# A change to a kernel

A Trainium2 kernel in raw Bass. Each change is traced through the code before it is run; then its result is given, and at the end why.

## The inputs

From the reference program:

~~~python
kernel_name = 'mk_sandwich_d2_jaxref_r8_55eb37'
~~~

The reference program's inputs, by name, type and shape:

~~~text
L0_attn_x: float32 [2, 1024, 256]
L0_attn_wq: float32 [256, 256]
L0_attn_wk: float32 [256, 64]
L0_attn_wv: float32 [256, 64]
L0_attn_wo: float32 [256, 256]
L0_ffn_W_fc: float32 [1024, 256]
L0_ffn_W_proj: float32 [256, 1024]
L1_attn_W_in: float32 [256, 1216]
L1_attn_W_out: float32 [512, 256]
L1_attn_dt_bias: float32 [64]
L1_attn_A_log: float32 [64]
L1_attn_D_param: float32 [64]
L1_attn_B_bias: float32 [64, 64]
L1_attn_C_bias: float32 [64, 64]
L1_attn_rope_freqs: float32 [64, 32]
L1_attn_norm_w: float32 [512]
L1_ffn_factors: float32 [8, 256, 256]
L1_ffn_bias: float32 [256]
~~~

## The kernel

This version passes the check below. Parts that the changes do not touch are left out, as marked.

~~~python
from contextlib import ExitStack
import numpy as np
import concourse.bass as bass
from concourse import mybir
F32 = mybir.dt.float32
BF16 = mybir.dt.bfloat16
I32 = mybir.dt.int32
ALU = mybir.AluOpType
ACT = mybir.ActivationFunctionType
AX = mybir.AxisListType.X
P = 128
BLOCKS = 4
ARENA = 43392
C = 256
KC = C // P
EPS_LN = 1e-5
# ... lines 17 to 21 left out
MAX_BANKS = (0, 1, 5)
EPS_FF = float(np.finfo(np.float32).eps)
HID, GROUP = 1024, 64
HK = HID // P
HEADS, HD, NS = 64, 8, 64
DI = HEADS * HD
ROT = NS // 2
EPS_SS = 1e-6
Q = 64
PAIRS = HEADS // 2
ROUND = 1.5 * 2.0 ** 23
RANK = 8
# ... lines 34 to 70 left out
        self.region, self.used = region, 0
    def take(self, *shape, dt=F32, parts=P):
        n = int(np.prod(shape))
        words = n if dt == F32 else (n + 1) // 2
        flat = self.region[0:parts, self.used:self.used + words]
        self.used += words
        if dt != F32:
            flat = flat.bitcast(dt)
        assert self.used <= self.region.shape[1], self.used
        if len(shape) == 1:
            return flat
        names = "abcdef"[:len(shape)]
        return flat.rearrange(f"p ({' '.join(names)}) -> p {' '.join(names)}", **dict(zip(names, shape)))
def build(nc, x, wq, wk, wv, wo, w_fc, w_proj, w_in, w_out, dt_bias, a_log, d_param, b_bias, c_bias, freqs, norm_w,
          factors, bias, ident_d, cos_d, sin_d, masks_d, reset_d, pick_d, spread_d, steps_d, heads_d, out):
    NB, T, _ = x.shape
    NT = T // P
# ... lines 88 to 91 left out
    with ctx:
        def sb(name, shape, dt=F32):
            return ctx.enter_context(nc.sbuf_tensor(name, shape, dt))
        def sem(name):
            return ctx.enter_context(nc.semaphore(name))
        PS = ctx.enter_context(nc.psum_tensor("PS", [P, 8, 512], F32))
        def psb(bank, n=1):
# ... lines 99 to 108 left out
        w_in_s = sb("w_in_s", [P, KC, 2 * DI + 3 * NS])
        w_out_s = sb("w_out_s", [P, DI // P, C])
        nw_s = sb("nw_s", [P, DI // P])
        fsum = sb("fsum", [P, KC, C])
        bias_s = sb("bias_s", [P, C])
# ... lines 114 to 119 left out
        X = sb("X", [P, NT, C])
        S = sb("S", [P, NT, C])
        XN = S
        XT = sb("XT", [P, KC, T])
        bst = sb("bst", [P, NT, 6])
        mv = sb("mv", [P, NT, 2])
        var = sb("var", [P, 2 * NT])
        rs0 = sb("rs0", [P, 2 * NT])
        nwt = sb("nwt", [P, 2, 2 * NT])
        rstd = sb("rstd", [P, 2 * NT])
        seed = sb("seed", [P, 2 * NT], I32)
        coef = sb("coef", [P, NT])
        mcoef = sb("mcoef", [P, 4, NT])
        carried = sb("carried", [P, NT])
        region = sb("region", [P, ARENA])
        sbl = sb
        arena = Arena(region)
# ... lines 137 to 163 left out
        AG = sb("AG", [P, C])
        AL = sb("AL", [P, C])
        AG2 = sb("AG2", [P, C])
        ATT = sb("ATT", [P, KC, P])
        attention_used = arena.used
        arena = Arena(region)
        hT = arena.take(HK, T)
# ... lines 171 to 184 stand in the diff
        ones_b = arena.take(T, dt=BF16)
        steps_f = arena.take(T)[0:112]
        heads_f = arena.take(4 * P)
        assert arena.used <= attention_used
        arena.used = attention_used
        XF = arena.take(NT, C)
        arena.used = attention_used
        TW = arena.take(2, 2048)
# ... lines 193 to 198 left out
        ternary_used = arena.used
        setup_used = attention_used + 4096
        arena = Arena(region)
        XS = arena.take(NT, DI)
        XV = arena.take(4, T)
        XW = arena.take(NT, DI)
# ... lines 205 to 225 left out
        prep_used = arena.used
        arena.used = shared
# ... lines 228 to 238 left out
        MT = S[:].rearrange("p t c -> p (t c)").rearrange("p (r t) -> p r t", r=2)
        arena.used = max(arena.used, setup_used, prep_used)
# ... lines 241 to 247 stand in the diff
        small_at = arena.used
        NFZ = arena.take(PAIRS, P, dt=BF16)
# ... lines 250 to 252 left out
        loop_used = arena.used
        arena.used = small_at
        masks_f = arena.take(2 * P + H0 * WIN)
        bb = arena.take(2, 2, NS, parts=PAIRS)
# ... lines 257 to 261 left out
        assert arena.used <= small_at + PAIRS * P // 2, arena.used - small_at
        arena.used = shared
        SZ = arena.take(2, DI)
        GT = arena.take(2, DI // P, P)
        GQ = arena.take(DI)
# ... lines 267 to 269 left out
        s_w = sem("weights_loaded")
# ... lines 271 to 273 left out
        s_x = sem("x_loaded")
        s_xn = sem("xn_ready")
        s_xtp = sem("xn_transposed")
        s_xt = sem("xt_ready")
# ... lines 278 to 305 left out
        s_wo = sem("wo_done")
        s_s = sem("block_out_ready")
# ... lines 308 to 311 left out
        s_sq = sem("gated_squares_ready")
        s_rp = sem("row_params_ready")
        s_na = sem("decay_rates_ready")
        s_fs = sem("factor_sum_ready")
# ... lines 316 to 318 left out
        s_wts = sem("ternary_stored")
        s_w1 = sem("ff_weights_loaded")
# ... lines 321 to 326 left out
        s_qs = sem("mean_squares_ready")
# ... lines 328 to 330 left out
        s_in = sem("in_proj_ready")
        s_inc = sem("in_proj_copied")
# ... lines 333 to 356 left out
        s_fz = sem("turn_weights_loaded")
        s_fzz = sem("turn_weights_zeroed")
        s_kw = sem("loop_constants_loaded")
        s_kc = sem("loop_constants_ready")
# ... lines 361 to 365 left out
        s_nz = sem("negative_turn_weights_ready")
# ... lines 367 to 389 left out
        s_gtc = sem("gated_t_copied")
# ... lines 391 to 393 left out
        s_fac = sem("factors_loaded")
        s_xf = sem("x_moved")
        block = ctx.enter_context(nc.Block())
        NLOAD = 13
# ... lines 398 to 403 left out
        def _(sp):
            row = lambda v, n: v.rearrange("(o n) -> o n", o=1).to_broadcast([P, n])
            xv = lambda b: x[b:b + 1].rearrange("o (t p) c -> p (o t) c", p=P)
            sp.dma_start(X[:], xv(0)).then_inc(s_x, 16)
# ... lines 408 to 413 left out
            ):
                sp.dma_start(dst, src, allow_slow_non_contiguous=True).then_inc(s_first, 16)
# ... lines 416 to 426 left out
            ):
                sp.dma_start(dst, src, allow_slow_non_contiguous=True).then_inc(s_w, 16)
            sp.dma_start(TW[:, 0].rearrange("p (k n) -> p k n", k=HK), w_fc.rearrange("(k p) n -> p k n", p=P)).then_inc(s_wt, 16)
            sp.dma_start(TW[:, 1].rearrange("p (k n) -> p k n", k=KC), w_proj.rearrange("(k p) n -> p k n", p=P)).then_inc(s_wt, 16)
            def loop_constants():
# ... lines 432 to 439 left out
                for k in range(4):
                    for q in range(3):
                        r = 32 * q + 8 * k
                        sp.dma_start(FZ[r:r + 8].rearrange("r (i k) c -> r k i c", k=4)[:, k], rates[k, q]).then_inc(s_fz, 16)
                sp.dma_start(parts_d[:, 3, :], ones_b).then_inc(s_fz, 16)
            for b in range(NB):
# ... lines 446 to 450 left out
                if b == 0:
# ... lines 452 to 463 stand in the diff
                sp.dma_start(parts_d[:, 0:3, :], LP).then_inc(s_lps, 16)
                sp.wait_ge(s_lps, (b + 1) * 16)
                sp.wait_ge(s_fz, 13 * 16)
                cum = parts_d[0:HEADS].rearrange("(i q) a t -> (q a) i t", q=8)
                low = parts_d[HEADS:].rearrange("(i q) a t -> (q a) i t", q=8)
                for lo, hi, done in ((0, 1, s_mv0), (1, PAIRS // 4, s_mv)):
                    for q in range(3):
                        sp.dma_start(MV[32 * q:32 * q + 32, lo:hi], cum[:, lo:hi]).then_inc(done, 16)
                    sp.dma_start(MV[96:128, lo:hi], low[:, lo:hi]).then_inc(done, 16)
# ... lines 473 to 493 left out
                slots(LAST, True)
# ... lines 495 to 500 stand in the diff
        @block.gpsimd
        def _(pool):
# ... lines 503 to 505 left out
            def loop_constants():
                pool.wait_ge(s_qxt, NT)
                pool.wait_ge(s_w, 16 * NLOAD)
                nc.gpsimd.memset(FZ, 0.0)
# ... lines 510 to 592 left out
            for b in range(NB):
# ... lines 594 to 604 left out
                if b > 0:
                    pool.wait_ge(s_x, (b + 1) * 16)
                    nc.gpsimd.tensor_tensor(X[:], XF, onesc[:].unsqueeze(2).to_broadcast([P, NT, C]), ALU.mult)
                    pool.drain().then_inc(s_xf, 1)
                for i in range(NT):
# ... lines 610 to 617 left out
                    ):
                        src = part[:, r, H0:20, :].unsqueeze(2)
# ... lines 620 to 627 left out
                for half in range(2):
                    for k in range(1, HK):
                        pool.wait_ge(s_hq, b * 16 + half * HK + k + 1)
                        nc.gpsimd.tensor_tensor(HQ[:, 0], HQ[:, 0], HQ[:, k], ALU.add)
# ... lines 632 to 636 left out
                nc.gpsimd.tensor_tensor(LS[64:128], LS[64:128], LQ[64:128, 0], ALU.subtract)
# ... lines 638 to 640 left out
                nc.gpsimd.tensor_tensor(LQ[64:128, 2], LS[64:128], LQ[64:128, 1], ALU.subtract).then_inc(s_lq, 1)
                def slots(it):
                    for k in range(4):
                        n, r = it * 4 + k, k % 2
                        pool.wait_ge(s_pm, at(b, n))
                        nc.gpsimd.tensor_tensor(PB1[:, r], PB1[:, r], PB2, ALU.add).then_inc(s_bb, 1)
                slots(0)
                with pool.Fori(1, LAST) as it:
                    slots(it)
# ... lines 650 to 657 stand in the diff
            act.wait_ge(s_first, 16 * NFIRST)
            nc.scalar.copy(identb[:], ident[:])
            nc.scalar.copy(masks[:], masks_f)
            nc.scalar.mul(nident[:], ident[:], -1.0).then_inc(s_wb, 1)
            def late_constants():
# ... lines 663 to 667 left out
                nc.scalar.copy(heads, heads_f.rearrange("p (k c) -> p k c", k=4)).then_inc(s_kc, 1)
                act.drain()
                act.wait_ge(s_fz, 13 * 16)
                dst = [w1T.rearrange("p k h -> p (k h)"), w2T.rearrange("p k c -> p (k c)")]
                for u in range(8):
                    act.wait_ge(s_wtp, u + 1)
                    nc.scalar.copy(dst[u // 4][:, (u % 4) * 512:(u % 4 + 1) * 512], PS[:, u % 4, :]).then_inc(s_wtc, 1)
                act.wait_ge(s_wtc, 8)
                act.dma_start(w1T_d, dst[0]).then_inc(s_wts, 16)
                act.dma_start(w2T_d, dst[1]).then_inc(s_wts, 16)
                nc.scalar.activation(rate[64:128], alog[64:128], ACT.Exp)
                act.drain()
                nc.scalar.mul(rate[64:128], rate[64:128], -1.0).then_inc(s_na, 1)
            for b in range(NB):
                transposed_input(b, 0)
                act.wait_ge(s_one, b + 1)
                for i in range(NT + 2):
# ... lines 685 to 693 left out
                    if 0 < i <= NT:
# ... lines 695 to 698 left out
                        dst = qx[:, :, 0:3, :]
                        nc.scalar.copy(dst, SP1[:, n % 2, 0:H0, :].unsqueeze(2).to_broadcast(list(dst.shape))).then_inc(s_qxq, 1)
# ... lines 701 to 712 left out
                for step in plan:
# ... lines 714 to 719 left out
                    elif kind == "local2":
                        act.wait_ge(s_slu, b * NT + i + 1)
                        nc.scalar.activation(PLE[:], PL[:], ACT.Exp).then_inc(s_ple, 1)
                    elif kind == "local3":
# ... lines 724 to 726 left out
                    elif kind == "rows":
# ... lines 728 to 730 left out
                    elif kind == "flush":
# ... lines 732 to 734 left out
                    elif kind == "out2":
                        act.wait_ge(s_att, b * NT + i + 1)
                        nc.scalar.mul(ATT[:], PS[:, 6, 0:KC * P].rearrange("p (k t) -> p k t", k=KC), 0.5).then_inc(s_atc, 1)
                    elif kind == "out3":
                        act.wait_ge(s_wo, b * NT + i + 1)
# ... lines 740 to 746 stand in the diff
                        u = half * HK + k
                        if k < HK:
# ... lines 749 to 751 left out
                        if k > 0:
                            act.wait_ge(s_hh, b * 16 + u)
# ... lines 754 to 759 stand in the diff
                        nc.scalar.copy(YF[:, c], PS[:, 5 + c, :]).then_inc(s_yfc, 1)
                    act.wait_ge(s_wts, 32 * half)
                    for j in range(2):
# ... lines 763 to 772 stand in the diff
                    act.wait_ge(s_ix, b * NT + i + 1)
                    nc.scalar.copy(XS[:, i, :], PS[:, i % 4, :]).then_inc(s_xc, 1)
# ... lines 775 to 783 left out
                nc.scalar.activation(LN[64:128], PS[64:128, 4:6, :].rearrange("p k t -> p (k t)"), ACT.Ln,
                                     scale=float(NS) ** -0.5).then_inc(s_ln, 1)
# ... lines 786 to 857 left out
                for i in range(NT + 2):
# ... lines 859 to 862 left out
                    if 0 < i <= NT:
# ... lines 864 to 866 left out
                        nc.scalar.activation(GQ, XS[:, n, :], ACT.Square, accum_out=gs[:, n:n + 1]).then_inc(s_sq, 1)
                        act.wait_ge(s_gt, b * NT + n + 1)
                        act.wait_ge(s_so, b * NT + max(n - 1, 0))
                        nc.scalar.copy(GT[:, n % 2], PS[:, 2 + n % 2, :].rearrange("p (k t) -> p k t", k=4)).then_inc(s_gtc, 1)
                    if i > 1:
                        n = i - 2
                        act.wait_ge(s_so, b * NT + n + 1)
                        nc.scalar.copy(S[:, n, :], PS[:, 4 + n % 2, 0:C]).then_inc(s_s, 1)
# ... lines 875 to 891 stand in the diff
                nc.vector.tensor_scalar(rs0[:, w].bitcast(I32), seed[:, w], -1, 0x5F3759DF, ALU.mult, ALU.add)
                dve.drain()
                for step in range(3):
                    nc.vector.tensor_tensor(nwt[:, 0, w], rs0[:, w], rs0[:, w], ALU.mult)
                    dve.drain()
                    nc.vector.tensor_tensor(nwt[:, 0, w], nwt[:, 0, w], nwt[:, 1, w], ALU.mult)
                    dve.drain()
# ... lines 899 to 933 stand in the diff
                    dve.wait_ge(s_qk, b * NT + i + 1)
# ... lines 935 to 943 left out
                    nc.vector.tensor_tensor(RA[:], RA[:], RB[:], ALU.add)
# ... lines 945 to 947 left out
                    nc.vector.tensor_tensor(RB[:], RA[:], SP1[:, r], ALU.subtract)
# ... lines 949 to 951 left out
                    nc.vector.tensor_tensor(SP3[:, r], RB[:], SP2[:, r], ALU.subtract)
                    dve.drain().then_inc(s_spl, 1)
                p = 0
                for step in plan:
                    kind, i = step[:2]
                    if kind == "max":
                        _, _, h, nh, k0, nk = step
                        dve.wait_ge(s_sm, b * npieces + p + 1)
                        src = PS[:, MAX_BANKS[p % 3], 0:nh * nk * P].rearrange("p (h k) -> p h k", h=nh)
                        nc.vector.reduce_max(MB[:, h:h + nh, k0 // 4], src, AX).then_inc(s_smu, 1)
                        p += 1
                    elif kind == "local1":
# ... lines 964 to 967 left out
                        nc.vector.tensor_tensor(PL[:].rearrange("p (h k) -> p h k", h=H0), sl,
                                                ML[:].unsqueeze(2).to_broadcast([P, H0, WIN]), ALU.subtract).then_inc(s_slu, 1)
                    elif kind == "local2":
# ... lines 971 to 973 left out
                    elif kind == "split":
# ... lines 975 to 983 left out
                        nc.vector.scalar_tensor_tensor(NR[:], top, -1.0, MX[:, 0, :], ALU.mult, ALU.subtract)
                        dve.drain()
                        nc.vector.tensor_copy(MX[:, 1, :], NR[:])
                        dve.drain()
# ... lines 988 to 997 stand in the diff
                        for n, o in enumerate((og, ol)):
# ... lines 999 to 1003 left out
                                                                   g=G0).unsqueeze(3).to_broadcast([P, G0, HPG, D0]), ALU.mult)
# ... lines 1005 to 1028 stand in the diff
                nc.vector.tensor_tensor(BSQ, BCD[:, :, 0:2 * NS], BCD[:, :, 0:2 * NS], ALU.mult)
                dve.drain()
                nc.vector.tensor_reduce(var[:, 0:2 * NT], BSQ.rearrange("p t (w n) -> p (t w) n", w=2), AX, ALU.add)
                dve.drain()
                nc.vector.tensor_scalar(var[:, 0:2 * NT], var[:, 0:2 * NT], 1.0 / NS, EPS_SS, ALU.mult, ALU.add)
                dve.wait_ge(s_lg, b + 1)
# ... lines 1035 to 1041 stand in the diff
                dve.drain()
                nc.vector.tensor_scalar(LH, CUM, rate[:], None, ALU.mult)
# ... lines 1044 to 1046 left out
                nc.vector.tensor_tensor(LS[64:128], LH[64:128], LN[64:128], ALU.subtract)
                dve.drain()
                nc.vector.tensor_tensor(WH[64:128].rearrange("h (k s) -> h k s", s=Q),
                                        lh[:, :, Q - 1:Q].to_broadcast([HEADS, T // Q, Q]), ls, ALU.subtract).then_inc(s_lh, 1)
# ... lines 1051 to 1053 left out
                nc.vector.tensor_tensor(LRES, LH, LP[:, 0], ALU.subtract)
# ... lines 1055 to 1060 left out
                nc.vector.tensor_tensor(LP[:, 2], LRES, LP[:, 1], ALU.subtract).then_inc(s_lp, 1)
# ... lines 1062 to 1070 left out
                def products(n, k):
# ... lines 1072 to 1080 left out
                    nc.vector.scalar_tensor_tensor(PC2, XV[:, 3], g(3), T2[:, k % 2], ALU.add, ALU.mult).then_inc(s_pm, 1)
                def rotated_c(n, k):
                    dve.wait_ge(s_pm, at(b, n))
                    nc.vector.tensor_tensor(PC1[:, k % 2], PC1[:, k % 2], PC2, ALU.add).then_inc(s_bc, 1)
                def mixing(n, k):
# ... lines 1086 to 1092 left out
                    nc.vector.tensor_tensor_scan(SS[:, k % 2].rearrange("p e k -> p (e k)"),
                                                 DEC[:, k % 2].rearrange("p e k -> p (e k)"),
                                                 PS[:, 5, 15:271], 0.0, ALU.mult, ALU.add).then_inc(s_ss, 1)
                def pair_outputs(n):
# ... lines 1097 to 1104 left out
                    nc.vector.tensor_tensor(YT, YT, y[:, 1], ALU.add)
                    dve.drain()
                    nc.vector.tensor_tensor(own, own, YT, ALU.add).then_inc(s_yd, 2)
# ... lines 1108 to 1120 left out
                mixing(PAIRS - 1, 3)
                pair_outputs(PAIRS - 2)
# ... lines 1123 to 1142 stand in the diff
                dve.drain()
                for i in range(NT):
                    last = nc.vector.tensor_scalar(X[:, i, :], X[:, i, :], carried[:, i:i + 1], None, ALU.subtract)
                last.then_inc(s_res, 1)
                dve.drain()
        @block.tensor
        def _(pe):
            mm = nc.tensor.matmul
# ... lines 1151 to 1153 left out
            def late_constants():
# ... lines 1155 to 1161 left out
                for u in range(8):
                    if u >= 4:
                        pe.wait_ge(s_wtc, u - 3)
                    for q in range(4):
                        if u < 4:
                            k, h = u // 2, (u % 2) * 4 + q
                            src = TW[:, 0, h * C + k * P:h * C + (k + 1) * P]
                        else:
                            h, k = (u - 4) * 2 + q // 2, q % 2
# ... lines 1171 to 1184 stand in the diff
                    if i < NT:
                        bank = PS[:, 4 + i % 2, :]
                        pe.wait_ge(s_qk, b * NT + max(i - 1, 0))
                        for k in range(KC):
                            mm(bank[:, 0:384], XT[:, k, i * P:(i + 1) * P], wqkv[:, k, :], start=k == 0, stop=k == KC - 1)
                        if i == 0:
                            for row, n, t0 in ((0, 32, 0), (32, 32, 16), (64, 64, 48)):
                                for k in range(KC):
                                    last = mm(bank[row:row + n, 384:448], XT[:, k, t0:t0 + n], wqkv[:, k, 320:384],
                                              start=k == 0, stop=k == KC - 1)
                        else:
                            for k in range(KC):
                                last = mm(bank[:, 384:448], XT[:, k, i * P - 16:i * P + 112], wqkv[:, k, 320:384],
                                          start=k == 0, stop=k == KC - 1)
                        last.then_inc(s_qkv, 1)
                    if i >= 2:
                        n = i - 2
                        pe.wait_ge(s_w, 16 * NLOAD)
# ... lines 1203 to 1221 left out
                for step in plan:
# ... lines 1223 to 1247 left out
                    elif kind == "local3":
                        pe.wait_ge(s_w, 16 * NLOAD)
                        pe.wait_ge(s_plt, b * NT + i + 1)
                        pe.wait_ge(s_s, b * BLOCKS * NT + max(i - 1, 0))
# ... lines 1252 to 1261 left out
                    elif kind == "rows":
                        pe.wait_ge(s_w, 16 * NLOAD)
# ... lines 1264 to 1283 left out
                    elif kind == "out1":
# ... lines 1285 to 1289 left out
                        pe.wait_ge(s_s, b * BLOCKS * NT + i)
# ... lines 1291 to 1295 left out
                    elif kind == "out2":
                        pe.wait_ge(s_at, b * NT + i + 1)
                        for k in range(KC):
                            last = nc.tensor.transpose(PS[:, 6, k * P:(k + 1) * P], AG2[:, k * P:(k + 1) * P], ident[:])
                        last.then_inc(s_att, 1)
                    elif kind == "out3":
                        pe.wait_ge(s_atc, b * NT + i + 1)
                        for k in range(KC):
                            last = mm(PS[:, 7, 0:C], ATT[:, k, :], wo_s[:, k, :], start=k == 0, stop=k == KC - 1)
# ... lines 1305 to 1311 stand in the diff
                else:
                    pe.wait_ge(s_w1, b * 32)
                s0 = b * BLOCKS * NT + NT
                for half in range(2):
                    for k in range(HK):
                        u = half * HK + k
                        pe.wait_ge(s_rl, b * 16 + max(u - 3, 0))
                        for c in range(KC):
# ... lines 1320 to 1325 stand in the diff
                        for k in range(HK):
                            last = mm(PS[:, 5 + c, :], w2T[:, k, c * P:(c + 1) * P],
                                      hT[:, k, half * 512:(half + 1) * 512], start=k == 0, stop=k == HK - 1)
                        last.then_inc(s_yf, 1)
                    pe.wait_ge(s_hs, b * 2 + half + 1)
                    for i in range(half * 4, half * 4 + 4):
                        last = mm(PS[:, 4, i:i + 1], HQ[:, 0, (i % 4) * P:(i % 4 + 1) * P], onesc[:], start=True, stop=True)
                    last.then_inc(s_qs, 1)
                    pe.wait_ge(s_yfc, b * 4 + half * 2 + 2)
                    for j in range(2):
                        for i in range(2):
                            for c in range(KC):
# ... lines 1338 to 1350 stand in the diff
                    if i > 3:
                        pe.wait_ge(s_xc, b * NT + i - 3)
                    for c in range(KC):
# ... lines 1354 to 1361 stand in the diff
                    last = tr(PS[:, 4 + i // 4, (i % 4) * P:(i % 4 + 1) * P],
                              DT[:, i].rearrange("p c h -> p (c h)"), ident[:])
                last.then_inc(s_dtt, 1)
                for i in range(3, NT):
                    project_x(i)
                pe.wait_ge(s_xc, (b + 1) * NT)
                pe.wait_ge(s_bd, b + 1)
                for i in range(NT):
                    pe.wait_ge(s_xv, b * NT + max(i - 1, 0))
                    for k in range(4):
                        v = BN[:, i].rearrange("p (w i two) -> p w two i", w=2, two=2)[:, k // 2, k % 2]
                        for q in range(4):
                            last = mm(PS[32 * q:32 * q + 32, 6 + i % 2, k * P:(k + 1) * P], v,
# ... lines 1375 to 1377 left out
                pe.wait_ge(s_w, 16 * NLOAD)
                pe.wait_ge(s_eh, b + 1)
                for k, src in ((1, ELH), (2, WH)):
# ... lines 1381 to 1417 left out
                def gram(n, k, half):
                    r = k % 2
                    if half == 0:
                        pe.wait_ge(s_w, 16 * NLOAD)
# ... lines 1422 to 1432 left out
                def chunk_sums(n, k):
# ... lines 1434 to 1437 left out
                    for i in range(NT):
                        for h in range(2):
                            w = 2 if i < NT - 1 else 1
                            to = PS[64 * h:64 * h + 64, 5, 16:272].rearrange("p (e k) -> p e k", k=16)
# ... lines 1442 to 1462 left out
                def turn_outputs(n, k):
# ... lines 1464 to 1467 left out
                    for q in range(4):
                        o = q % 2
                        for c in range(2):
                            k = q // 2 * 2 + c
                            to = PS[64 * o:64 * o + 64, 7, k * P:(k + 1) * P].rearrange("p (g r e) -> p g r e", g=4, r=2)
# ... lines 1473 to 1494 left out
                pe.wait_ge(s_nz, b + 1)
                pe.wait_ge(s_fz, 13 * 16)
                pe.wait_ge(s_fzz, 2)
                pe.wait_ge(s_kc, 1)
# ... lines 1499 to 1511 left out
                for i in range(NT + 2):
                    if i < NT:
                        pe.wait_ge(s_sz, b * NT + max(i - 1, 0))
                        for c in range(KC):
                            last = mm(PS[:, i % 2, :], XT[:, c, i * P:(i + 1) * P], w_in_s[:, c, 0:DI],
                                      start=c == 0, stop=c == KC - 1)
                        last.then_inc(s_zp, 1)
                    if 0 < i <= NT:
                        n = i - 1
                        pe.wait_ge(s_gg, b * NT + n + 1)
                        pe.wait_ge(s_gtc, b * NT + max(n - 1, 0))
# ... lines 1523 to 1525 left out
                    if i > 1:
                        n = i - 2
                        pe.wait_ge(s_gtc, b * NT + n + 1)
                        pe.wait_ge(s_s, b * BLOCKS * NT + 2 * NT + max(n - 1, 0))
# ... lines 1530 to 1540 stand in the diff
    inv_freq = (1.0 / 10000.0 ** (np.arange(0, D0, 2, dtype=np.float32) / D0)).astype(np.float32)
    angles = t[:, None] * np.concatenate([inv_freq, inv_freq])[None, :]
# ... lines 1543 to 1586 left out
~~~

## The check

Each version is built for the chip and then run in the instruction-level simulator with its race detector on. The run must end, and the outputs must be finite and agree with the reference within bounds. A version can fail by a data race, a semaphore race, a deadlock, NaN or inf, wrong values, a read of memory that it has not written, or a refusal by the build. The simulator fills memory that was never written with NaN and refuses most reads of bytes that still belong to an earlier tile.

## Change 1, to the kernel above

~~~diff
--- before.py
+++ after.py
@@ -171,14 +171,18 @@
         HQ = arena.take(HK, 512)
         RL = arena.take(2, 512)
         YF = arena.take(KC, 512)
+        fac = arena.take(KC, RANK, C)
+        arena.used = attention_used + 2 * 2048
         w1T = arena.take(KC, HID)
         w2T = arena.take(HK, C)
-        fac = arena.take(KC, RANK, C)
+        weights_used = arena.used
         w1T_d = nc.dram_tensor("w1T_scratch", (P, KC * HID), F32, kind="Internal").ap()
         w2T_d = nc.dram_tensor("w2T_scratch", (P, HK * C), F32, kind="Internal").ap()
         onesc = sbl("onesc", [P, 1])
         touch = sbl("touch", [P, 1])
         gs = sbl("gs", [P, NT])
+        mvx = sbl("mvx", [P, NT, 2])
+        rsx = sbl("rsx", [P, NT])
         arena = Arena(region)
         arena.used = spare_at
         FE = arena.take(3, 8, P, dt=BF16, parts=PAIRS)
@@ -241,7 +245,7 @@
         DEC = arena.take(2, 16, 16)
         UI = arena.take(4, 2, 2, HD, NT)
         US = arena.take(2, NT, 2, 2, HD, 2)
-        assert ternary_used <= arena.used, (ternary_used, arena.used)
+        assert max(ternary_used, weights_used) <= arena.used, (ternary_used, arena.used)
         NL = arena.take(HEADS, Q, dt=BF16)
         steps = arena.take(T, dt=BF16)
         FZ = arena.take(PAIRS, P, dt=BF16)
@@ -452,12 +456,9 @@
                     loop_constants()
                 sp.wait_ge(s_s, b * BLOCKS * NT + NT)
                 if b == 0:
+                    sp.wait_ge(s_kc, 1)
                     sp.dma_start(fac[:, 0], factors[:, 0:P, :].rearrange("r p e -> p r e")).then_inc(s_fac, 16)
                     sp.dma_start(fac[:, 1], factors[:, P:, :].rearrange("r p e -> p r e")).then_inc(s_fac, 16)
-                else:
-                    sp.wait_ge(s_wts, 32)
-                    sp.dma_start(w1T.rearrange("p k h -> p (k h)"), w1T_d).then_inc(s_w1, 16)
-                    sp.dma_start(w2T.rearrange("p k c -> p (k c)"), w2T_d).then_inc(s_w1, 16)
                 sp.wait_ge(s_s, b * BLOCKS * NT + 2 * NT)
                 sp.dma_start(RST, reset_d).then_inc(s_rst, 16)
                 sp.wait_ge(s_lp, b + 1)
@@ -495,6 +496,9 @@
                 if b + 1 < NB:
                     sp.wait_ge(s_gg, b * NT + 1)
                     sp.dma_start(XF, xv(b + 1)).then_inc(s_x, 16)
+                    sp.wait_ge(s_wts, 32)
+                    sp.dma_start(w1T.rearrange("p k h -> p (k h)"), w1T_d).then_inc(s_w1, 16)
+                    sp.dma_start(w2T.rearrange("p k c -> p (k c)"), w2T_d).then_inc(s_w1, 16)
                 sp.wait_ge(s_res, b + 1)
                 sp.dma_start(out[b:b + 1].rearrange("o (t p) c -> p (o t) c", p=P), X[:]).then_inc(s_out, 16)
             sp.wait_ge(s_out, 16 * NB)
@@ -650,8 +654,8 @@
                 slots(LAST)
         @block.scalar
         def _(act):
-            def transposed_input(b, block):
-                for i in range(NT):
+            def transposed_input(b, block, lo=0, hi=NT):
+                for i in range(lo, hi):
                     act.wait_ge(s_xtp, b * BLOCKS * NT + block * NT + i + 1)
                     nc.scalar.copy(XT[:, :, i * P:(i + 1) * P],
                                    PS[:, 6 + i % 2, 0:KC * P].rearrange("p (k t) -> p k t", k=KC)).then_inc(s_xt, 1)
@@ -740,7 +744,7 @@
                         nc.scalar.copy(S[:, i, :], PS[:, 7, 0:C]).then_inc(s_s, 1)
                 if b == 0:
                     late_constants()
-                transposed_input(b, 1)
+                transposed_input(b, 1, 0, 4)
                 s0 = b * BLOCKS * NT + NT
                 for half in range(2):
                     for k in range(HK + 1):
@@ -754,6 +758,8 @@
                             act.wait_ge(s_qs, b * 2 + half)
                             nc.scalar.activation(HQ[:, k - 1], hT[:, k - 1, half * 512:(half + 1) * 512],
                                                  ACT.Square).then_inc(s_hq, 1)
+                    if half == 0:
+                        transposed_input(b, 1, 4, NT)
                     for c in range(KC):
                         act.wait_ge(s_yf, b * 4 + half * 2 + c + 1)
                         act.wait_ge(s_y, b * 4 + half * 2)
@@ -763,10 +769,12 @@
                         act.wait_ge(s_y, b * 4 + half * 2 + j + 1)
                         i = half * 4 + 2 * j
                         nc.scalar.copy(S[:, i:i + 2, :].rearrange("p t c -> p (t c)"), PS[:, (7, 5)[j], :]).then_inc(s_s, 2)
-                transposed_input(b, 2)
-                act.wait_ge(s_fz, 13 * 16)
-                nc.scalar.mul(NFZ[0:96], FZ[0:96], -1.0).then_inc(s_nz, 1)
+                transposed_input(b, 2, 0, 4)
                 for i in range(NT):
+                    if i == 4:
+                        act.wait_ge(s_fz, 13 * 16)
+                        nc.scalar.mul(NFZ[0:96], FZ[0:96], -1.0).then_inc(s_nz, 1)
+                        transposed_input(b, 2, 4, NT)
                     act.wait_ge(s_in, b * NT + i + 1)
                     nc.scalar.copy(BCD[:, i, :], PS[:, 2 + i % 2, 0:3 * NS]).then_inc(s_inc, 1)
                 def copy_x(i):
@@ -875,17 +883,17 @@
                 transposed_input(b, 3)
         @block.vector
         def _(dve):
-            def moments(src, arrived=None):
-                for i in range(NT):
+            def moments(src, lo, hi, arrived=None, to=mv):
+                for i in range(lo, hi):
                     if arrived is not None:
                         dve.wait_ge(s_s, arrived + i + 1)
                     nc.vector.bn_stats(bst[:, i, :], src[:, i, :])
                 dve.drain()
-                for i in range(NT):
-                    nc.vector.bn_aggr(mv[:, i, :], bst[:, i, :])
-                dve.drain()
-            def root(dst, width=NT):
-                w = slice(0, width)
+                for i in range(lo, hi):
+                    nc.vector.bn_aggr(to[:, i, :], bst[:, i, :])
+                dve.drain()
+            def root(dst, lo, hi):
+                w = slice(lo, hi)
                 nc.vector.tensor_scalar(seed[:, w], var[:, w].bitcast(I32), 1, None, ALU.logical_shift_right)
                 nc.vector.tensor_scalar(nwt[:, 1, w], var[:, w], -0.5, None, ALU.mult)
                 dve.drain()
@@ -899,35 +907,39 @@
                     nc.vector.scalar_tensor_tensor(dst[:, w] if step == 2 else rs0[:, w], nwt[:, 0, w], 1.5,
                                                    rs0[:, w], ALU.add, ALU.mult)
                     dve.drain()
-            def norm_input(X=X):
-                moments(X)
-                nc.vector.tensor_scalar(var[:, 0:NT], mv[:, :, 1], EPS_LN, None, ALU.add)
-                dve.drain()
-                root(rstd)
-                for i in range(NT):
-                    nc.vector.tensor_scalar(XN[:, i, :], X[:, i, :], mv[:, i, 0:1], rstd[:, i:i + 1], ALU.subtract,
+            def input_root(lo, hi, of=mv, to=rstd):
+                nc.vector.tensor_scalar(var[:, lo:hi], of[:, lo:hi, 1], EPS_LN, None, ALU.add)
+                dve.drain()
+                root(to, lo, hi)
+            def normalise(src, lo, hi, of=mv, by=rstd):
+                for i in range(lo, hi):
+                    nc.vector.tensor_scalar(XN[:, i, :], src[:, i, :], of[:, i, 0:1], by[:, i:i + 1], ALU.subtract,
                                             ALU.mult).then_inc(s_xn, 1)
-            def norm_output(block, rms=False):
+            def output_root(lo, hi, rms=False):
                 if rms:
-                    nc.vector.tensor_tensor(var[:, 0:NT], rstd[:, 0:NT], rstd[:, 0:NT], ALU.mult)
+                    nc.vector.tensor_tensor(var[:, lo:hi], rstd[:, lo:hi], rstd[:, lo:hi], ALU.mult)
                     dve.drain()
-                    nc.vector.tensor_tensor(var[:, 0:NT], var[:, 0:NT], mv[:, :, 1], ALU.mult)
+                    nc.vector.tensor_tensor(var[:, lo:hi], var[:, lo:hi], mv[:, lo:hi, 1], ALU.mult)
                     dve.drain()
-                    nc.vector.tensor_scalar(var[:, 0:NT], var[:, 0:NT], EPS_LN, None, ALU.add)
+                    nc.vector.tensor_scalar(var[:, lo:hi], var[:, lo:hi], EPS_LN, None, ALU.add)
                 else:
-                    nc.vector.tensor_scalar(var[:, 0:NT], mv[:, :, 1], EPS_LN, None, ALU.add)
-                dve.drain()
-                root(coef)
+                    nc.vector.tensor_scalar(var[:, lo:hi], mv[:, lo:hi, 1], EPS_LN, None, ALU.add)
+                dve.drain()
+                root(coef, lo, hi)
                 if rms:
-                    nc.vector.tensor_tensor(coef[:], coef[:], rstd[:, 0:NT], ALU.mult)
+                    nc.vector.tensor_tensor(coef[:, lo:hi], coef[:, lo:hi], rstd[:, lo:hi], ALU.mult)
                     dve.drain()
-                for i in range(NT):
+            def add_output(block, lo, hi):
+                for i in range(lo, hi):
                     nc.vector.scalar_tensor_tensor(X[:, i, :], S[:, i, :], coef[:, i:i + 1], X[:, i, :], ALU.mult, ALU.add)
-                nc.vector.tensor_tensor(mcoef[:, block], mv[:, :, 0], coef[:], ALU.mult)
+                nc.vector.tensor_tensor(mcoef[:, block, lo:hi], mv[:, lo:hi, 0], coef[:, lo:hi], ALU.mult)
                 dve.drain()
             for b in range(NB):
-                dve.wait_ge(s_x, (b + 1) * 16)
-                norm_input(XF if b else X)
+                if b == 0:
+                    dve.wait_ge(s_x, 16)
+                    moments(X, 0, NT)
+                    input_root(0, NT)
+                    normalise(X, 0, NT)
                 dve.wait_ge(s_first, 16 * NFIRST)
                 for i in range(NT):
                     r = i % 2
@@ -988,10 +1000,15 @@
                         nc.vector.tensor_tensor(MX[:, 2, :], NR[:], MX[:, 1, :], ALU.subtract).then_inc(s_mx, 1)
                         dve.drain()
                     elif kind == "out1":
-                        if b == 0 and i == NT - 1:
-                            dve.wait_ge(s_w, 16 * NLOAD)
-                            for k in range(DI // P):
-                                nc.vector.tensor_scalar(w_out_s[:, k, :], w_out_s[:, k, :], nw_s[:, k:k + 1], None, ALU.mult)
+                        if i >= NT - 2:
+                            lo, hi = (0, 4) if i == NT - 2 else (4, NT - 2)
+                            dve.wait_ge(s_xf, b)
+                            moments(S, lo, hi, b * BLOCKS * NT)
+                            output_root(lo, hi)
+                            add_output(0, lo, hi)
+                            moments(X, lo, hi)
+                            input_root(lo, hi)
+                            normalise(X, lo, hi)
                         dve.wait_ge(s_ot, b * NT + i + 1)
                         og = PS[:, 6, :].rearrange("p (h g d) -> p g h d", h=HPG, g=G0)
                         ol = PS[:, 7, :].rearrange("p (h g d) -> p g h d", h=HPG, g=G0)
@@ -1005,24 +1022,45 @@
                         dve.drain()
                         dve.wait_ge(s_att, b * NT + i)
                         nc.vector.tensor_tensor(AG2[:], AG[:], AL[:], ALU.add).then_inc(s_at, 1)
-                moments(S, b * BLOCKS * NT)
-                dve.wait_ge(s_xf, b)
-                norm_output(0)
-                norm_input()
-                if b == 0:
-                    dve.wait_ge(s_fac, 32)
-                    nc.vector.tensor_reduce(fsum[:], fac.rearrange("p k r e -> p k e r"), AX, ALU.add).then_inc(s_fs, 1)
+                lo, hi = NT - 2, NT
                 for u in range(2 * HK):
                     dve.wait_ge(s_rl, b * 16 + u + 1)
                     nc.vector.tensor_tensor(hT[:, u % HK, (u // HK) * 512:(u // HK + 1) * 512], RL[:, u % 2],
                                             RL[:, u % 2], ALU.mult).then_inc(s_hh, 1)
-                dve.wait_ge(s_qs, (b + 1) * 2)
-                nc.vector.tensor_scalar(var[:, 0:NT], PS[:, 4, 0:NT], 1.0 / HID, EPS_FF, ALU.mult, ALU.add)
-                dve.drain()
-                root(rstd)
-                moments(S, b * BLOCKS * NT + NT)
-                norm_output(1, rms=True)
-                norm_input()
+                    if u == 0:
+                        moments(S, lo, hi, b * BLOCKS * NT)
+                    elif u == 1:
+                        output_root(lo, hi)
+                    elif u == 2:
+                        add_output(0, lo, hi)
+                        moments(X, lo, hi)
+                    elif u == 3:
+                        input_root(lo, hi)
+                    elif u == 4:
+                        normalise(X, lo, hi)
+                    elif u == HK - 1 and b == 0:
+                        dve.wait_ge(s_fac, 32)
+                        nc.vector.tensor_reduce(fsum[:], fac.rearrange("p k r e -> p k e r"), AX, ALU.add)
+                        dve.wait_ge(s_w, 16 * NLOAD)
+                        for k in range(DI // P):
+                            last = nc.vector.tensor_scalar(w_out_s[:, k, :], w_out_s[:, k, :], nw_s[:, k:k + 1], None, ALU.mult)
+                        last.then_inc(s_fs, 1)
+                    elif u == HK:
+                        dve.wait_ge(s_qs, b * 2 + 1)
+                        nc.vector.tensor_scalar(var[:, 0:4], PS[:, 4, 0:4], 1.0 / HID, EPS_FF, ALU.mult, ALU.add)
+                        dve.drain()
+                for lo, hi in ((0, 4), (4, NT)):
+                    if lo:
+                        dve.wait_ge(s_qs, (b + 1) * 2)
+                        nc.vector.tensor_scalar(var[:, lo:hi], PS[:, 4, lo:hi], 1.0 / HID, EPS_FF, ALU.mult, ALU.add)
+                        dve.drain()
+                    root(rstd, lo, hi)
+                    moments(S, lo, hi, b * BLOCKS * NT + NT)
+                    output_root(lo, hi, rms=True)
+                    add_output(1, lo, hi)
+                    moments(X, lo, hi)
+                    input_root(lo, hi)
+                    normalise(X, lo, hi)
                 dve.wait_ge(s_inc, (b + 1) * NT)
                 nc.vector.tensor_tensor(DTA, BCD[:, :, 2 * NS:], dtb[:].unsqueeze(1).to_broadcast([P, NT, HEADS]),
                                         ALU.add).then_inc(s_ab, 1)
@@ -1035,7 +1073,7 @@
                 nc.vector.scalar_tensor_tensor(DT[:, :, 0], DTA, 1e-30, DTE, ALU.max, ALU.add)
                 nc.vector.scalar_tensor_tensor(DT[:, :, 1], DTA, 1e-30, DTE, ALU.max, ALU.add).then_inc(s_dt, 1)
                 dve.drain()
-                root(rstd, 2 * NT)
+                root(rstd, 0, 2 * NT)
                 dve.wait_ge(s_dtt, b + 1)
                 dve.wait_ge(s_rst, (b + 1) * 16)
                 nc.vector.tensor_tensor_scan(CUM, RST, PS[:, 4:6, :].rearrange("p k t -> p (k t)"), 0.0, ALU.mult, ALU.add).then_inc(s_cum, 1)
@@ -1123,20 +1161,43 @@
                 for i in range(NT):
                     dve.wait_ge(s_sz, b * NT + i + 1)
                     nc.vector.tensor_tensor(XS[:, i, :], XS[:, i, :], SZ[:, i % 2], ALU.mult).then_inc(s_gg, 1)
+                    if i == 4:
+                        dve.wait_ge(s_sq, b * NT + 4)
+                        nc.vector.tensor_scalar(var[:, 0:4], gs[:, 0:4], 1.0 / DI, EPS_SS, ALU.mult, ALU.add)
+                        dve.drain()
+                        root(rstd, 0, 4)
+                    elif i == 5:
+                        moments(S, 0, 4, b * BLOCKS * NT + 2 * NT)
+                    elif i == 6:
+                        output_root(0, 4, rms=True)
+                add_output(2, 0, 4)
+                moments(X, 0, 4)
+                input_root(0, 4)
+                normalise(X, 0, 4)
                 dve.wait_ge(s_sq, (b + 1) * NT)
-                nc.vector.tensor_scalar(var[:, 0:NT], gs[:], 1.0 / DI, EPS_SS, ALU.mult, ALU.add)
-                dve.drain()
-                root(rstd)
-                moments(S, b * BLOCKS * NT + 2 * NT)
-                norm_output(2, rms=True)
-                norm_input()
+                nc.vector.tensor_scalar(var[:, 4:NT], gs[:, 4:NT], 1.0 / DI, EPS_SS, ALU.mult, ALU.add)
+                dve.drain()
+                root(rstd, 4, NT)
+                moments(S, 4, NT, b * BLOCKS * NT + 2 * NT)
+                output_root(4, NT, rms=True)
+                add_output(2, 4, NT)
+                moments(X, 4, NT)
+                input_root(4, NT)
+                normalise(X, 4, NT)
                 for i in range(NT):
+                    if i == 4 and b + 1 < NB:
+                        dve.wait_ge(s_x, (b + 2) * 16)
+                        moments(XF, 0, NT, to=mvx)
+                        input_root(0, NT, of=mvx, to=rsx)
                     dve.wait_ge(s_f, b * NT + i + 1)
-                    nc.vector.scalar_tensor_tensor(S[:, i, :], PS[:, i % 2, 0:C], RANK ** -0.5, bias_s[:],
+                    nc.vector.scalar_tensor_tensor(S[:, i, :], PS[:, i % 4, 0:C], RANK ** -0.5, bias_s[:],
                                                    ALU.mult, ALU.add).then_inc(s_s, 1)
                 dve.drain()
-                moments(S)
-                norm_output(3)
+                moments(S, 0, NT)
+                output_root(0, NT)
+                add_output(3, 0, NT)
+                if b + 1 < NB:
+                    normalise(XF, 0, NT, of=mvx, by=rsx)
                 nc.vector.tensor_tensor(mcoef[:, 0:2], mcoef[:, 0:2], mcoef[:, 2:4], ALU.add)
                 dve.drain()
                 nc.vector.tensor_tensor(carried[:], mcoef[:, 0], mcoef[:, 1], ALU.add)
@@ -1171,14 +1232,14 @@
                             src = TW[:, 1, k * HID + h * P:k * HID + (h + 1) * P]
                         last = tr(PS[:, u % 4, q * P:(q + 1) * P], src, ident[:])
                     last.then_inc(s_wtp, 1)
-            def transpose_input(b, block):
-                for i in range(NT):
+            def transpose_input(b, block, lo=0, hi=NT):
+                for i in range(lo, hi):
                     pe.wait_ge(s_xn, b * BLOCKS * NT + block * NT + i + 1)
                     pe.wait_ge(s_xt, b * BLOCKS * NT + block * NT + max(i - 1, 0))
                     for k in range(KC):
                         last = tr(PS[:, 6 + i % 2, k * P:(k + 1) * P], XN[:, i, k * P:(k + 1) * P], ident[:])
                     last.then_inc(s_xtp, 1)
-                pe.wait_ge(s_xt, b * BLOCKS * NT + (block + 1) * NT)
+                pe.wait_ge(s_xt, b * BLOCKS * NT + block * NT + hi)
             for b in range(NB):
                 transpose_input(b, 0)
                 for i in range(NT + 2):
@@ -1305,7 +1366,8 @@
                         last.then_inc(s_wo, 1)
                 if b == 0:
                     late_constants()
-                transpose_input(b, 1)
+                pe.wait_ge(s_s, b * BLOCKS * NT + NT)
+                transpose_input(b, 1, 0, 4)
                 if b == 0:
                     pe.wait_ge(s_rp, 1)
                     pe.wait_ge(s_wtc, 8)
@@ -1320,6 +1382,8 @@
                             last = mm(PS[:, u % 4, :], w1T[:, c, k * P:(k + 1) * P],
                                       XT[:, c, half * 512:(half + 1) * 512], start=c == 0, stop=c == KC - 1)
                         last.then_inc(s_h, 1)
+                    if half == 0:
+                        transpose_input(b, 1, 4, NT)
                     pe.wait_ge(s_hh, b * 16 + (half + 1) * HK)
                     pe.wait_ge(s_s, s0 + half * 4)
                     for c in range(KC):
@@ -1338,13 +1402,6 @@
                                 last = tr(PS[:, (7, 5)[j], i * C + c * P:i * C + (c + 1) * P],
                                           YF[:, c, (2 * j + i) * P:(2 * j + i + 1) * P], ident[:])
                         last.then_inc(s_y, 1)
-                transpose_input(b, 2)
-                for i in range(NT):
-                    pe.wait_ge(s_inc, b * NT + max(i - 1, 0))
-                    for c in range(KC):
-                        last = mm(PS[:, 2 + i % 2, 0:3 * NS], XT[:, c, i * P:(i + 1) * P], w_in_s[:, c, 2 * DI:],
-                                  start=c == 0, stop=c == KC - 1)
-                    last.then_inc(s_in, 1)
                 def project_x(i):
                     if i == 2:
                         pe.wait_ge(s_inc, (b + 1) * NT)
@@ -1354,8 +1411,19 @@
                         last = mm(PS[:, i % 4, :], XT[:, c, i * P:(i + 1) * P], w_in_s[:, c, DI:2 * DI], start=c == 0,
                                   stop=c == KC - 1)
                     last.then_inc(s_ix, 1)
-                for i in range(3):
-                    project_x(i)
+                pe.wait_ge(s_s, s0 + NT)
+                transpose_input(b, 2, 0, 4)
+                for i in range(NT):
+                    if i == 4:
+                        for n in range(2):
+                            project_x(n)
+                        transpose_input(b, 2, 4, NT)
+                    pe.wait_ge(s_inc, b * NT + max(i - 1, 0))
+                    for c in range(KC):
+                        last = mm(PS[:, 2 + i % 2, 0:3 * NS], XT[:, c, i * P:(i + 1) * P], w_in_s[:, c, 2 * DI:],
+                                  start=c == 0, stop=c == KC - 1)
+                    last.then_inc(s_in, 1)
+                project_x(2)
                 pe.wait_ge(s_w, 16 * NLOAD)
                 pe.wait_ge(s_dt, b + 1)
                 for i in range(NT):
@@ -1530,11 +1598,15 @@
                         for k in range(4):
                             last = mm(PS[:, 4 + n % 2, 0:C], GT[:, n % 2, k, :], w_out_s[:, k, :], start=k == 0, stop=k == 3)
                         last.then_inc(s_so, 1)
-                transpose_input(b, 3)
+                pe.wait_ge(s_gtc, (b + 1) * NT)
+                transpose_input(b, 3, 0, 4)
+                pe.wait_ge(s_fs, 1)
                 for i in range(NT):
-                    pe.wait_ge(s_s, b * BLOCKS * NT + 3 * NT + max(i - 1, 0))
+                    if i == 4:
+                        transpose_input(b, 3, 4, NT)
+                    pe.wait_ge(s_s, b * BLOCKS * NT + 3 * NT + max(i - 3, 0))
                     for c in range(KC):
-                        last = mm(PS[:, i % 2, 0:C], XT[:, c, i * P:(i + 1) * P], fsum[:, c, :], start=c == 0, stop=c == KC - 1)
+                        last = mm(PS[:, i % 4, 0:C], XT[:, c, i * P:(i + 1) * P], fsum[:, c, :], start=c == 0, stop=c == KC - 1)
                     last.then_inc(s_f, 1)
 def constants(T):
     t = np.arange(T, dtype=np.float32)
~~~

### Trace

1. The hunks in order.
- Arena: `fac` moves to follow `YF`; `w1T`, `w2T` move to `attention_used + 4096`; `mvx`, `rsx` are new.
- The assert gains `weights_used`.
- SP: `fac` loads gain `wait_ge(s_kc, 1)`; the `w1T`/`w2T` reloads move to the end of the previous batch.
- ACT: `transposed_input` gets a range and is split 0-3 / 4-7 in blocks 1 and 2; the `NFZ` multiply moves to i == 4.
- DVE: the norm helpers take ranges; work moves into `out1`, the `s_hh` loop, the gated loop and the last block; the next batch's input norm is prefetched.
- PE: transposes are split, `project_x(0)` and `project_x(1)` come earlier, the last block rotates over four banks, and `s_fs` is awaited there.

2. Attention tail. At `out1` i=6, DVE runs `moments(S, 0, 4, ...)` and needs `s_s` up to base+4; at i=7 it needs base+6. Could it wait on itself? PE's `out1` has `pe.wait_ge(s_s, b * BLOCKS * NT + i)`, so tiles 0..i-1 are already required before the outputs that DVE handles. Six is at most seven, so no cycle forms. `normalise` then overwrites `S[:, 0:4]` and `S[:, 4:6]`, while ACT writes only tiles 6 and 7. X is protected by `dve.wait_ge(s_xf, b)`.

3. Feed-forward, half 0. DVE's u=0 step needs `s_s` base+8, which ACT gives at the last `out3`. Tiles 6 and 7 are normalised at u=4, which needs `s_rl` 5. PE's half 0 reads only XT columns 0:512, filled by transposes 0-3, so it does not need tiles 6 and 7. After half 0, PE transposes 4-7 and ACT copies them in the same program position. For i=4 PE waits `s_xt` block base+3, then at the end base+8. Banks 6 and 7 are thus drained before `PS[:, 5 + c]` reaches bank 6.

4. Is bank 4 shared by the early `s_qs` read and PE's second-half write? DVE reads `PS[:, 4, 0:4]` at u=8 before it can give `s_hh` 10. PE's second group waits for `s_hs`, which needs squares through `s_hh` 16. The read therefore precedes the write. `var[:, 0:4]` is untouched until `root(rstd, 0, 4)`. The first tile range replaces `rstd` only for 0:4, while 4:8 follows after `s_qs` 2.

5. Block 1 to 2. Second-half ACT writes touch S tiles 4-7; DVE normalises 0-3. PE's reads of old tiles 4-7 ended in half 0, before those writes. PE waits `s0 + NT` before using banks 6 and 7 again, so the last bank 7 and bank 5 copies are over. ACT's XT writes to columns 0:512 do not meet half 1's reads of 512:1024.

6. Block 2 projections. PE issues in-projections 0-3, then `project_x(0)` and `project_x(1)` to banks 0 and 1, then transposes 4-7. ACT copies BCD 0-3, multiplies `NFZ`, and copies the same transposes. Neither waits for `s_xc` before ACT can give it: only i>3 does. Bank 2 is reused by `project_x(2)` after `s_inc` 8. The ordering closes.

7. Gated loop. At i=4 DVE waits `s_sq` 4, which ACT gives for n=3 after `s_gg` 4. At i=5 it waits `s_s` for tile 3, which ACT gives in its iteration 5 after `s_gg` 5; DVE has issued `s_gg` 6 by then. `root(rstd, 0, 4)` precedes `output_root(0, 4, rms=True)`, and no intervening call rewrites those four columns. PE waits `s_gtc` for all eight before block 3 transposes, so banks 2 and 3 are free.

8. Last block. Four-bank rotation: i=4 reuses bank 0 and waits for one DVE evacuation, `3 * NT + 1`; i=7 waits for four. These match `PS[:, i % 4]`. DVE at i=4 waits for `s_x` (b+2)*16, supplied by SP after `s_gg`, so it does not depend on this loop. The prefetch uses `mvx` and `rsx`; scratch `var`, `rs0` and `nwt` are free there. `normalise(XF, ...)` writes S after `add_output(3)` has read it and drained. The next batch's `s_xn` base, 32, follows exactly after 8 signals per block.

9. New weight placement. Reload happens after `s_gg` b*8+1, which follows all of DVE's pair outputs; the same guard already frees XF at `attention_used`. Batch 0's scratch stores are awaited by ACT with `s_wts` 32 before half 1's S is released, so block 2 cannot overwrite them too soon. PE finishes reading `w1T`, `w2T` before the final `s_y`. The tensors allocated beside TW (lines 193 to 198) are left out, as is the size behind the assert; neither shows a failure.

10. `fac` now covers words 14336 to 18432 of the region, the old `w1T` and `w2T` place. Could it overwrite setup data? `sp.wait_ge(s_kc, 1)` covers ACT's copies of `steps_f` and `heads_f`. `ones_b` is read by SP's DMA that signals `s_fz`, and SP does not await `s_fz` before loading `fac`. The Trainium skill's DMA page says DMAs are not ordered by a shared queue in general. `spare_at` stands in left-out lines, so the overlap is not established; this suspicion stays open.

11. Scaling of `w_out_s` now sits at u=7 under `s_w`, before `s_fs`. PE's gated projections follow later DVE signals, and `fsum` is awaited directly with `s_fs` 1. DVE's wait for `s_fac` cannot deadlock: ACT's late constants precede the half-0 work.

12. All count and bank checks close. The riskiest new access is the `fac` load into recycled attention space: `s_s` NT and `s_kc` 1 order it after the attention and the constants, with `ones_b` as the residual doubt. The forecast is a pass, with a data race as the main alternative.

Verdict before the run: it passes the check (chance of passing: 64 in 100).

### Result

The version passed the check.

## Why change 1 passed

A near version failed with a data race:

~~~text
PsumBankConflict: PSUM bank conflict (core 0): Activation READ(PS) and the earlier PE WRITE(PS) both use PSUM bank 7, partitions 0-31, and nothing orders them: the earlier instruction is PE instruction #6609 and engine Activation is only synchronized with PE instructions through #6605.
Prior Instruction I-14498 :  PE Matmult out=[dt.float32@PS_set+3712:[[4096, 128], [1, 128]]] in=[dt.float32@ident_set:[[128, 128], [1, 128]], dt.float32@S_set+384:[[2048, 128], [1, 128]]] start_tensor_calc=True stop_tensor_calc=True is_transpose=True tile_size=(128, 128) tile_position=(0, 0)  update:S[xn_transposed]++1
[cut]
~~~

From that version to this one:

~~~diff
--- before.py
+++ after.py
@@ -1367,4 +1367,5 @@
                 if b == 0:
                     late_constants()
+                pe.wait_ge(s_s, b * BLOCKS * NT + NT)
                 transpose_input(b, 1, 0, 4)
                 if b == 0:
~~~

The easiest place to break is the attention tail. `transpose_input` puts odd tiles in bank 7 through `PS[:, 6 + i % 2, ...]`. The last `out3` product sits in the same bank until ACT's `nc.scalar.copy(S[:, i, :], PS[:, 7, 0:C])` has read it.

In the old kernel `norm_input()` came after `moments(S, b * BLOCKS * NT)`, so an `s_xn` signal of block 1 implied all eight `s_s` increments. The change normalises tiles 0-3 at `out1` with i = 6, after a wait for only base+4, so `s_xn` no longer covers the last copies. The new `pe.wait_ge(s_s, b * BLOCKS * NT + NT)` restores that order.

The near version differs only by lacking this wait. Its message names a PE transpose at `PS_set+3712` (7·512 + 128, bank 7) from `S_set+384` (tile 1, second half) that updates `xn_transposed`. ACT's read was synchronised only through PE #6605, and the write is #6609. The read is likely the last `out3` copy, in a batch after the first: in batch 0, PE's `s_wtc` waits in `late_constants` follow that copy in ACT's order.

The rule is in the message, and the Trainium skill's PSUM page says the same: a PE write and an ACT access to one bank and quadrant must be ordered.

On a chip. No chip run of this version is shown, and a pass in the simulator leaves that open.

The trace in hindsight. The forecast was right, but no step examined the hazard that the near run exposes.
- Step 1 leaves the added wait before `transpose_input(b, 1, 0, 4)` out of its PE list. Step 5 closes only the later `s0 + NT` wait.
- Step 12, "All count and bank checks close", claims more than the trace checked: bank 7 between the last `out3` copy and block 1's tile 1 was never checked, though the added wait makes it safe.
- Step 2, "ACT writes only tiles 6 and 7", does not follow from the `s_s` wait at i = 6: `moments(S, 0, 4, ...)` waits only for base+4 and runs before the `s_ot` wait. The ranges stay disjoint.

The doubt in step 10 over `fac` and `ones_b` rested on the left-out `spare_at`; the simulator reported no race there. Step 9 also left unseen lines open.

To carry over. When normalisation is split so that early tiles are signalled before the previous block's last output is copied, check that the PE still waits for that copy before its transposes write the same PSUM bank.
